# A change to a kernel

A Trainium2 kernel in Tile for eight cores. Each change is traced through the code before it is run; then its result is given, and at the end why.

## The inputs

From the reference program:

~~~python
kernel_name = 'mk_sandwich_d2_jaxref_r8_121982'
~~~

The reference program's inputs, by name, type and shape, before any split over the cores:

~~~text
L0_attn_X: bfloat16 [2, 1024, 128]
L0_attn_W_qkv: bfloat16 [128, 3072]
L0_attn_W_out: bfloat16 [1024, 128]
L0_ffn_norm_weight: bfloat16 [128]
L0_ffn_router_w: bfloat16 [8, 128]
L0_ffn_sw1: bfloat16 [128, 512]
L0_ffn_sb1: bfloat16 [512]
L0_ffn_sw2: bfloat16 [512, 128]
L0_ffn_sb2: bfloat16 [128]
L0_ffn_ew1: bfloat16 [8, 128, 512]
L0_ffn_eb1: bfloat16 [8, 512]
L0_ffn_ew2: bfloat16 [8, 512, 128]
L0_ffn_eb2: bfloat16 [8, 128]
L1_attn_Wq: bfloat16 [2048, 128]
L1_attn_Wk: bfloat16 [2048, 128]
L1_attn_Wv: bfloat16 [2048, 128]
L1_attn_Wo: bfloat16 [128, 2048]
L1_attn_lambda_q1: bfloat16 [8, 128]
L1_attn_lambda_k1: bfloat16 [8, 128]
L1_attn_lambda_q2: bfloat16 [8, 128]
L1_attn_lambda_k2: bfloat16 [8, 128]
L1_attn_rms_scale: bfloat16 [256]
L1_ffn_w1_w: bfloat16 [512, 128]
L1_ffn_w1_s: bfloat16 [512]
L1_ffn_w2_w: bfloat16 [512, 128]
L1_ffn_w2_s: bfloat16 [512]
L1_ffn_h1_w: bfloat16 [512, 512]
L1_ffn_h1_s: bfloat16 [512]
L1_ffn_h2_w: bfloat16 [512, 512]
L1_ffn_h2_s: bfloat16 [512]
L1_ffn_w3_w: bfloat16 [128, 512]
L1_ffn_w3_s: bfloat16 [128]
~~~

## The kernel

This version passes the check below.

~~~python
import math
import concourse.bass as bass
from concourse import mybir
from concourse.masks import make_identity
AF = mybir.ActivationFunctionType
ALU = mybir.AluOpType
BF, F16, F32, I32, U32 = (
    mybir.dt.bfloat16,
    mybir.dt.float16,
    mybir.dt.float32,
    mybir.dt.int32,
    mybir.dt.uint32,
)
LAMBDA_INIT = 0.8 - 0.6 * math.exp(-0.3)
GROUPS = [list(range(8))]
L0_LIMIT = 68.0
L1_LIMIT = 78.0
F16_LIMIT = 3.0e7
def input_shard_spec():
    every = ("core_a", "core_b", "hbm")
    quad = ("core_b", "hbm")
    spec = {
        "L0_attn_X": ("core_a", None, None),
        "L0_attn_W_qkv": (None, quad),
        "L0_attn_W_out": (quad, None),
        "L1_attn_Wo": (None, every),
    }
    for n in ("Wq", "Wk", "Wv", "lambda_q1", "lambda_k1", "lambda_q2", "lambda_k2"):
        spec["L1_attn_" + n] = (every, None)
    return spec
def kernel(tc, ins, outs):
    nc = tc.nc
    V, S, G, T = nc.vector, nc.scalar, nc.gpsimd, nc.tensor
    out = outs[0]
    with (
        tc.tile_pool(name="cst", bufs=1) as cst,
        tc.tile_pool(name="ps", bufs=1, space=bass.MemoryType.PSUM) as ps,
    ):
        cur = {}
        def ptile(tag, shape, dt=F32):
            return ps.tile(shape, dt, name=tag, tag=tag, bufs=2)
        x = cst.tile([128, 8, 128], BF, name="x")
        xin = ins["L0_attn_X"][0].rearrange("(c p) f -> p c f", p=128)
        nc.sync.dma_start(out=x[:, 0:4, :], in_=xin[:, 0:4, :])
        nc.sync.dma_start(out=x[:, 4:8, :], in_=xin[:, 4:8, :])
        W = cst.tile([128, 768], BF, name="W")
        nc.scalar.dma_start(out=W[:], in_=ins["L0_attn_W_qkv"][:, :])
        Wo0 = cst.tile([128, 2, 128], BF, name="Wo0")
        nc.scalar.dma_start(out=Wo0[:], in_=ins["L0_attn_W_out"].rearrange("(j p) f -> p j f", p=128))
        pid_v = nc.vector.partition_id()
        b4 = nc.vector.snap((pid_v // 4) * 4)
        g2 = nc.vector.snap((pid_v % 4) * 2)
        rows = cst.tile([128, 128], BF, name="rows")
        G.memset(rows[:], 0.0)
        layout = [
            (0, 32, ins["L0_ffn_eb1"].rearrange("e (c p) -> (e c) p", p=128)),
            (32, 4, ins["L0_ffn_sb1"].rearrange("(c p) -> c p", p=128)),
            (36, 1, ins["L0_ffn_norm_weight"].rearrange("(c p) -> c p", p=128)),
            (37, 8, ins["L0_ffn_router_w"][:, :]),
            (45, 4, ins["L1_ffn_w1_s"].rearrange("(c p) -> c p", p=128)),
            (49, 4, ins["L1_ffn_w2_s"].rearrange("(c p) -> c p", p=128)),
            (53, 4, ins["L1_ffn_h1_s"].rearrange("(c p) -> c p", p=128)),
            (57, 4, ins["L1_ffn_h2_s"].rearrange("(c p) -> c p", p=128)),
            (61, 1, ins["L1_ffn_w3_s"].rearrange("(c p) -> c p", p=128)),
            (62, 2, ins["L1_attn_rms_scale"].rearrange("(c p) -> c p", p=128)),
            (64, 1, ins["L1_attn_lambda_q1"][:, :]),
            (65, 1, ins["L1_attn_lambda_k1"][:, :]),
            (66, 1, ins["L1_attn_lambda_q2"][:, :]),
            (67, 1, ins["L1_attn_lambda_k2"][:, :]),
        ]
        wq1 = cst.tile([128, 2, 128], BF, name="wq1")
        wk1 = cst.tile([128, 2, 128], BF, name="wk1")
        wv1 = cst.tile([128, 2, 128], BF, name="wv1")
        wo1 = cst.tile([128, 256], BF, name="wo1")
        nc.sync.dma_start(out=wq1[:], in_=ins["L1_attn_Wq"].rearrange("(j p) f -> p j f", p=128))
        nc.sync.dma_start(out=wk1[:], in_=ins["L1_attn_Wk"].rearrange("(j p) f -> p j f", p=128))
        nc.sync.dma_start(out=wv1[:], in_=ins["L1_attn_Wv"].rearrange("(j p) f -> p j f", p=128))
        nc.sync.dma_start(out=wo1[:], in_=ins["L1_attn_Wo"][:, :])
        for i, (r0, n, src) in enumerate(layout):
            nc.sync.dma_start(out=rows[r0 : r0 + n, :], in_=src)
        ew1 = cst.tile([128, 9, 512], BF, name="ew1")
        ew2 = cst.tile([128, 9, 4, 128], BF, name="ew2")
        nc.sync.dma_start(out=ew1[:, 0:8, :], in_=ins["L0_ffn_ew1"].rearrange("e d h -> d e h"))
        nc.sync.dma_start(out=ew1[:, 8, :], in_=ins["L0_ffn_sw1"][:, :])
        for e in range(8):
            nc.sync.dma_start(out=ew2[:, e], in_=ins["L0_ffn_ew2"][e].rearrange("(c p) o -> p c o", p=128))
        nc.sync.dma_start(out=ew2[:, 8], in_=ins["L0_ffn_sw2"].rearrange("(c p) o -> p c o", p=128))
        b2 = cst.tile([9, 128], BF, name="b2")
        nc.sync.dma_start(out=b2[0:8, :], in_=ins["L0_ffn_eb2"][:, :])
        nc.sync.dma_start(out=b2[8:9, :], in_=ins["L0_ffn_sb2"].rearrange("(c p) -> c p", p=128))
        w1n = cst.tile([128, 4, 128], BF, name="w1n")
        w2n = cst.tile([128, 4, 128], BF, name="w2n")
        h1n = cst.tile([128, 4, 512], BF, name="h1n")
        h2n = cst.tile([128, 4, 512], BF, name="h2n")
        w3n = cst.tile([128, 512], BF, name="w3n")
        nc.sync.dma_start(out=w1n[:], in_=ins["L1_ffn_w1_w"].rearrange("(c p) f -> p c f", p=128))
        nc.sync.dma_start(out=w2n[:], in_=ins["L1_ffn_w2_w"].rearrange("(c p) f -> p c f", p=128))
        nc.sync.dma_start(out=h1n[:], in_=ins["L1_ffn_h1_w"].rearrange("(c p) f -> p c f", p=128))
        nc.sync.dma_start(out=h2n[:], in_=ins["L1_ffn_h2_w"].rearrange("(c p) f -> p c f", p=128))
        nc.sync.dma_start(out=w3n[:], in_=ins["L1_ffn_w3_w"][:, :])
        id32 = cst.tile([128, 128], F32, name="id32")
        make_identity(nc, id32[:])
        idb = cst.tile([128, 128], BF, name="idb")
        idh = cst.tile([128, 128], F16, name="idh")
        V.tensor_copy(idb[:], id32[:])
        V.tensor_copy(idh[:], id32[:])
        ident = {F32: id32, BF: idb, F16: idh}
        ones32 = cst.tile([128, 128], F32, name="ones32")
        G.memset(ones32[:], 1.0)
        onesb = cst.tile([128, 1], BF, name="onesb")
        G.memset(onesb[:], 1.0)
        mhalf = cst.tile([128, 8], F32, name="mhalf")
        G.memset(mhalf[:], -0.5)
        bd = cst.tile([128, 128], F32, name="bd")
        G.memset(bd[:], 0.0)
        G.memset(bd[0:64, 0:64], 1.0)
        G.memset(bd[64:128, 64:128], 1.0)
        iota = cst.tile([128, 8], F32, name="iota")
        for e in range(8):
            G.memset(iota[:, e : e + 1], float(e))
        xo = cst.tile([128, 2, 128], BF, name="xo")
        V.tensor_copy(xo[:], x[:, bass.ds(g2, 2), :])
        def rsqrt_into(o, var, eps, n=1):
            t = cur["wk"].tile([128, 8], F32, name="rs_t")
            V.tensor_scalar(out=t[:, 0:n], in0=var, scalar1=1.0, scalar2=eps, op0=ALU.mult, op1=ALU.add)
            G.tensor_tensor(out=o, in0=t[:, 0:n], in1=mhalf[:, 0:n], op=ALU.pow)
        def stats(src, name):
            st = cur["wk"].tile([128, 6], F32, name="bst")
            V.bn_stats(st[:], src)
            mv = cur["wk"].tile([128, 2], F32, name=name)
            V.bn_aggr(mv[:], st[:])
            return mv
        pv = ptile("M", [128, 128], BF)
        T.transpose(pv[:], rows[:], idb[:])
        vec = cst.tile([128, 68], F32, name="vec")
        V.tensor_copy(vec[:], pv[:, 0:68])
        vecb = cst.tile([128, 36], BF, name="vecb")
        V.tensor_copy(vecb[:], pv[:, 0:36])
        nb1 = cst.tile([128, 36], F32, name="nb1")
        V.tensor_scalar(out=nb1[:], in0=vec[:, 0:36], scalar1=-1.0, scalar2=0.0, op0=ALU.mult, op1=ALU.add)
        gam = cst.tile([128, 2], F32, name="gam")
        gF = cst.tile([128, 1], F32, name="gF")
        def l0_guard():
            sq = cur["wk"].tile([128, 768], F32, name="sq", bufs=1)
            acc = cur["wk"].tile([128, 2], F32, name="sqacc")
            S.activation(sq[:], W[:], AF.Square, accum_out=acc[:, 0:1])
            S.activation(sq[:, 0:256], Wo0[:].rearrange("p a b -> p (a b)"), AF.Square, accum_out=acc[:, 1:2])
            pf = ptile("M", [128, 512])
            T.matmul(pf[:, 0:2], lhsT=ones32[:], rhs=acc[:], start=True, stop=True)
            f2 = cur["wk"].tile([128, 2], F32, name="f2")
            V.tensor_scalar(out=f2[:], in0=pf[:, 0:2], scalar1=1e17, scalar2=1.0, op0=ALU.min, op1=ALU.max)
            f1 = cur["wk"].tile([128, 1], F32, name="f1")
            V.tensor_tensor(out=f1[:], in0=f2[:, 0:1], in1=f2[:, 1:2], op=ALU.mult)
            V.tensor_scalar(out=gF[:], in0=f1[:], scalar1=F16_LIMIT, scalar2=0.0, op0=ALU.is_lt, op1=ALU.add)
            pg = ptile("O", [128, 4, 128])
            for p in range(2):
                for i in range(2):
                    w = W[:, p * 384 + i : (p + 1) * 384 : 3]
                    T.matmul(pg[:, 2 * p + i, :], lhsT=w, rhs=w, start=True, stop=True)
            gr = cur["wk"].tile([128, 4, 128], BF, name="gr", bufs=1)
            V.tensor_tensor(out=gr[:], in0=pg[:], in1=bd[:].unsqueeze(1).to_broadcast([128, 4, 128]), op=ALU.mult)
            pm = ptile("O", [128, 4, 128])
            for p in range(2):
                T.matmul(pm[:, p, :], lhsT=gr[:, 2 * p, :], rhs=gr[:, 2 * p + 1, :], start=True, stop=True)
                T.matmul(pm[:, 2 + p, :], lhsT=gr[:, 2 * p + 1, :], rhs=gr[:, 2 * p, :], start=True, stop=True)
            m = cur["wk"].tile([128, 4, 128], F32, name="gm", bufs=1)
            V.tensor_scalar(out=m[:], in0=pm[:], scalar1=1e16, scalar2=-1e16, op0=ALU.min, op1=ALU.max)
            pr = cur["wk"].tile([128, 2, 128], F32, name="gpr", bufs=1)
            V.tensor_tensor(out=pr[:], in0=m[:, 0:2, :], in1=m[:, 2:4, :], op=ALU.mult)
            rs = cur["wk"].tile([128, 2], F32, name="grs")
            V.tensor_reduce(out=rs[:], in_=pr[:], axis=mybir.AxisListType.X, op=ALU.add)
            pt = ptile("M", [128, 512])
            T.matmul(pt[:, 0:2], lhsT=bd[:], rhs=rs[:], start=True, stop=True)
            lim = (L0_LIMIT / (0.125 * 128.0)) ** 4
            V.tensor_scalar(out=gam[:], in0=pt[:, 0:2], scalar1=lim, scalar2=gF[:], op0=ALU.is_lt, op1=ALU.mult)
        def l0_head(DT):
            st = cur["st"].tile([128, 8, 6], F32, name="st0", tag="st0")
            mv = cur["st"].tile([128, 8, 2], F32, name="mv0", tag="mv0")
            rst = cur["st"].tile([128, 8], F32, name="rst0", tag="rst0")
            h = cur["st"].tile([128, 8, 128], DT, name="h0", tag="h0%s" % DT)
            hT = cur["st"].tile([128, 8, 128], DT, name="hT0", tag="hT0%s" % DT)
            for half in range(2):
                cs = range(4 * half, 4 * half + 4)
                sl = slice(4 * half, 4 * half + 4)
                for c in cs:
                    V.bn_stats(st[:, c, :], x[:, c, :])
                for c in cs:
                    V.bn_aggr(mv[:, c, :], st[:, c, :])
                rsqrt_into(rst[:, sl], mv[:, sl, 1], 1e-5, 4)
                pt = ptile("M", [128, 4, 128], DT)
                for c in cs:
                    V.tensor_scalar(out=h[:, c, :], in0=x[:, c, :], scalar1=mv[:, c, 0:1], scalar2=rst[:, c : c + 1], op0=ALU.subtract, op1=ALU.mult)
                    T.transpose(pt[:, c % 4, :], h[:, c, :], ident[DT][:])
                V.tensor_copy(hT[:, sl, :], pt[:])
            return hT
        def exchange(dst, src, pattern, kind):
            with tc.collective(replica_groups=GROUPS, shared_outs=[dst[:]], sems=1) as cc:
                (recv,) = cc.sems
                inc = cc.remote_dma_broadcast_einops(dst[:], src, remote_sem=recv, **{kind: pattern})
                cc.wait_inc(recv, inc, acquire=[dst[:]])
        def network(safe):
            D0 = F32 if safe else F16
            D1 = F32 if safe else BF
            sfx = "s" if safe else "f"
            hT = l0_head(D0)
            if safe:
                Wd = cur["st"].tile([128, 768], F32, name="W32")
                V.tensor_copy(Wd[:], W[:])
                Wod = cur["st"].tile([128, 2, 128], F32, name="Wo32")
                V.tensor_copy(Wod[:], Wo0[:])
            else:
                Wd, Wod = W, Wo0
            KT = [cur["st"].tile([128, 8, 128], D0, name="KT", tag="KT%d%s" % (p, sfx)) for p in range(2)]
            QT = [[cur["st"].tile([128, 4, 128], D0, name="QT", tag="QT%d%d%s" % (p, r, sfx)) for r in range(2)] for p in range(2)]
            Va = cur["st"].tile([128, 8, 4, 65], D0, name="Va", tag="Va" + sfx)
            G.memset(Va[:, :, :, 64:65], 1.0)
            hTr = hT[:].rearrange("d (g r) t -> d r g t", r=2)
            def scaled(o, i, g, eng):
                if safe:
                    V.tensor_copy(o, i)
                elif eng == "v":
                    V.tensor_scalar(out=o, in0=i, scalar1=g, scalar2=0.0, op0=ALU.mult, op1=ALU.add)
                else:
                    S.activation(o, i, AF.Copy, scale=g)
            def kproj(p):
                for half in range(2):
                    pk = ptile("M", [128, 4, 128])
                    T.matmul(pk[:], lhsT=Wd[:, p * 384 + 1 : (p + 1) * 384 : 3], rhs=hT[:, 4 * half : 4 * half + 4, :], start=True, stop=True)
                    scaled(KT[p][:, 4 * half : 4 * half + 4, :], pk[:], gF[:], "s" if half else "v")
            def qproj(p, r):
                pk = ptile("O", [128, 4, 128])
                T.matmul(pk[:], lhsT=Wd[:, p * 384 : (p + 1) * 384 : 3], rhs=hTr[:, r], start=True, stop=True)
                scaled(QT[p][r][:], pk[:], gam[:, p : p + 1], "s")
            def vproj(c2):
                pk = ptile("O", [128, 2, 256])
                for i in range(2):
                    T.matmul(pk[:, i, :], lhsT=hT[:, 2 * c2 + i, :], rhs=Wd[:, 2:768:3], start=True, stop=True)
                scaled(Va[:, 2 * c2 : 2 * c2 + 2, :, 0:64], pk[:].rearrange("p i (h d) -> p i h d", h=4), gF[:], "v" if c2 % 2 else "s")
            def attn0(p, r):
                On = cur["wk"].tile([128, 4, 128], D0, name="On", tag="On" + sfx)
                Os = [ptile("O", [128, 4, 65]) for j in range(2)]
                if not safe:
                    for c in range(8):
                        s = ptile("S", [128, 2, 512])
                        for j in range(2):
                            hs = slice(64 * j, 64 * j + 64)
                            T.matmul(s[:, j, :], lhsT=KT[p][hs, c, :], rhs=QT[p][r][hs], start=True, stop=True)
                        pt = cur["pp"].tile([128, 2, 512], BF, name="P0", tag="P", bufs=26)
                        S.activation(pt[:], s[:], AF.Exp, scale=0.125)
                        for j in range(2):
                            for g in range(4):
                                T.matmul(Os[j][:, g, :], lhsT=pt[:, j, g * 128 : (g + 1) * 128], rhs=Va[:, c, 2 * p + j, :],
                                         start=(c == 0 and g == 0), stop=(c == 7), skip_group_check=True)
                else:
                    for j in range(2):
                        hs = slice(64 * j, 64 * j + 64)
                        for g in range(4):
                            pT = safe_probs(lambda s, n: T.matmul(s[:, n, :], lhsT=QT[p][r][hs, g, :], rhs=KT[p][hs, 4 * n : 4 * n + 4, :], start=True, stop=True), 0.125)
                            for c in range(8):
                                T.matmul(Os[j][:, g, :], lhsT=pT[:, c, :], rhs=Va[:, c, 2 * p + j, :], start=(c == 0), stop=(c == 7))
                for j in range(2):
                    rl = cur["wk"].tile([128, 4], F32, name="rl0")
                    V.reciprocal(rl[:], Os[j][:, :, 64])
                    V.tensor_tensor(out=On[:, :, 64 * j : 64 * j + 64], in0=Os[j][:, :, 0:64], in1=rl[:].unsqueeze(2).to_broadcast([128, 4, 64]), op=ALU.mult)
                pt = ptile("M", [128, 4, 128], D0)
                for g in range(4):
                    T.transpose(pt[:, g, :], On[:, g, :], ident[D0][:])
                OT = cur["wk"].tile([128, 4, 128], D0, name="OT", tag="OT%d%s" % (p, sfx))
                V.tensor_copy(OT[:], pt[:])
                return OT
            def safe_probs(score, scale):
                s = ptile("S", [128, 2, 512])
                for n in range(2):
                    score(s, n)
                m = cur["wk"].tile([128, 1], F32, name="m")
                V.tensor_reduce(out=m[:], in_=s[:].rearrange("p a b -> p (a b)"), axis=mybir.AxisListType.X, op=ALU.max)
                nm = cur["wk"].tile([128, 1], F32, name="nm")
                V.tensor_scalar(out=nm[:], in0=m[:], scalar1=-scale, scalar2=0.0, op0=ALU.mult, op1=ALU.add)
                e = cur["wk"].tile([128, 8, 128], F32, name="e")
                S.activation(e[:].rearrange("p a b -> p (a b)"), s[:].rearrange("p a b -> p (a b)"), AF.Exp, scale=scale, bias=nm[:])
                pT = cur["wk"].tile([128, 8, 128], F32, name="pT")
                for n in range(2):
                    pt = ptile("M", [128, 4, 128])
                    for c in range(4):
                        T.transpose(pt[:, c, :], e[:, 4 * n + c, :], id32[:])
                    V.tensor_copy(pT[:, 4 * n : 4 * n + 4, :], pt[:])
                return pT
            def round0(r):
                OT = [attn0(p, r) for p in range(2)]
                po = ptile("M", [128, 4, 128])
                for g in range(4):
                    for p in range(2):
                        T.matmul(po[:, g, :], lhsT=OT[p][:, g, :], rhs=Wod[:, p, :], start=(p == 0), stop=(p == 1))
                snd = cur["wk"].tile([128, 8, 128], D0, name="snd", tag="snd" + sfx, bufs=1)
                G.memset(snd[:], 0.0)
                V.tensor_copy(snd[:, bass.ds(b4, 4), :], po[:])
                rcv = cur["wk"].tile([128, 8, 128], D0, name="rcv", tag="rcv" + sfx, bufs=1)
                exchange(rcv, snd[:], "R p S f -> S p R f", "rearrange")
                t2 = cur["wk"].tile([128, 4, 128], F32, name="t2", bufs=1)
                V.tensor_tensor(out=t2[:], in0=rcv[:, 0:4, :], in1=rcv[:, 4:8, :], op=ALU.add)
                V.tensor_tensor(out=t2[:, 0:2, :], in0=t2[:, 0:2, :], in1=t2[:, 2:4, :], op=ALU.add)
                o = cur["wk"].tile([128, 128], F32, name="o0")
                V.tensor_tensor(out=o[:], in0=t2[:, 0, :], in1=t2[:, 1, :], op=ALU.add)
                return o
            def residual(xin_, o, name):
                mv = stats(o, "mv_r")
                rs = cur["wk"].tile([128, 1], F32, name="rs_r")
                rsqrt_into(rs[:], mv[:, 1:2], 1e-5)
                t = cur["wk"].tile([128, 128], F32, name="ln_t")
                V.tensor_scalar(out=t[:], in0=o, scalar1=mv[:, 0:1], scalar2=rs[:], op0=ALU.subtract, op1=ALU.mult)
                xn = cur["wk"].tile([128, 128], F32, name=name)
                V.tensor_tensor(out=xn[:], in0=t[:], in1=xin_, op=ALU.add)
                return xn
            def ffn0(r, o):
                x1 = residual(xo[:, r, :], o[:], "x1")
                mv = stats(x1[:], "mv_n")
                rs = cur["wk"].tile([128, 1], F32, name="rs_n")
                t = cur["wk"].tile([128, 1], F32, name="rs_nt")
                V.tensor_scalar(out=t[:], in0=mv[:, 1:2], scalar1=1.0 + 1e-8, scalar2=1e-13, op0=ALU.mult, op1=ALU.add)
                G.tensor_tensor(out=rs[:], in0=t[:], in1=mhalf[:, 0:1], op=ALU.pow)
                n = cur["wk"].tile([128, 128], F32, name="n0")
                V.tensor_scalar(out=n[:], in0=x1[:], scalar1=mv[:, 0:1], scalar2=rs[:], op0=ALU.subtract, op1=ALU.mult)
                pn = ptile("M", [128, 512])
                T.transpose(pn[:, 0:128], n[:], id32[:])
                nTb = cur["wk"].tile([128, 128], BF, name="nTb")
                V.tensor_scalar(out=nTb[:], in0=pn[:, 0:128], scalar1=vec[:, 36:37], scalar2=0.0, op0=ALU.mult, op1=ALU.add)
                nT = cur["wk"].tile([128, 128], F32, name="nT")
                V.tensor_scalar(out=nT[:], in0=pn[:, 0:128], scalar1=vec[:, 36:37], scalar2=0.0, op0=ALU.mult, op1=ALU.add)
                pl = ptile("M", [128, 512])
                T.matmul(pl[:, 0:8], lhsT=nT[:], rhs=vec[:, 37:45], start=True, stop=True)
                z = cur["wk"].tile([128, 8], F32, name="z")
                V.tensor_scalar(out=z[:], in0=pl[:, 0:8], scalar1=-1.0, scalar2=80.0, op0=ALU.mult, op1=ALU.min)
                ez = cur["wk"].tile([128, 8], F32, name="ez")
                S.activation(ez[:], z[:], AF.Exp)
                pr = cur["wk"].tile([128, 8], F32, name="pr")
                V.tensor_scalar(out=pr[:], in0=ez[:], scalar1=1.0, scalar2=0.0, op0=ALU.add, op1=ALU.add)
                V.reciprocal(pr[:], pr[:])
                mx = cur["wk"].tile([128, 8], F32, name="mx")
                V.max(out=mx[:], in_=pr[:])
                ix = cur["wk"].tile([128, 8], U32, name="ix")
                V.max_index(out=ix[:], in_max=mx[:], in_values=pr[:])
                ixf = cur["wk"].tile([128, 2], F32, name="ixf")
                V.tensor_copy(ixf[:], ix[:, 0:2])
                sm = cur["wk"].tile([128, 1], F32, name="sm")
                V.tensor_tensor(out=sm[:], in0=mx[:, 0:1], in1=mx[:, 1:2], op=ALU.add)
                V.tensor_scalar(out=sm[:], in0=sm[:], scalar1=1e-6, scalar2=0.0, op0=ALU.add, op1=ALU.add)
                V.reciprocal(sm[:], sm[:])
                ws = cur["wk"].tile([128, 2], F32, name="ws")
                V.tensor_scalar(out=ws[:], in0=mx[:, 0:2], scalar1=sm[:], scalar2=0.0, op0=ALU.mult, op1=ALU.add)
                cb = cur["wk"].tile([128, 9], F32, name="cb")
                c2 = cur["wk"].tile([128, 8], F32, name="c2")
                G.memset(cb[:, 8:9], 1.0)
                V.tensor_scalar(out=c2[:], in0=iota[:], scalar1=ixf[:, 1:2], scalar2=ws[:, 1:2], op0=ALU.is_equal, op1=ALU.mult)
                V.tensor_scalar(out=cb[:, 0:8], in0=iota[:], scalar1=ixf[:, 0:1], scalar2=ws[:, 0:1], op0=ALU.is_equal, op1=ALU.mult)
                V.tensor_tensor(out=cb[:, 0:8], in0=cb[:, 0:8], in1=c2[:], op=ALU.add)
                pc = ptile("M", [128, 512])
                T.transpose(pc[0:9, 0:128], cb[:], id32[:])
                cT = cur["wk"].tile([9, 128], F32, name="cT")
                V.tensor_copy(cT[:], pc[0:9, 0:128])
                acc = None
                for e in range(9):
                    if e % 4 == 0:
                        eo = ptile("O", [128, 4, 128])
                    ph = ptile("M", [128, 4, 128])
                    for c in range(4):
                        T.matmul(ph[:, c, :], lhsT=ew1[:, e, c * 128 : (c + 1) * 128], rhs=nTb[:], start=True, stop=True)
                    hb = cur["wk"].tile([128, 4, 128], BF, name="hb", tag="hb", bufs=4)
                    V.tensor_tensor(out=hb[:], in0=ph[:], in1=nb1[:, 4 * e : 4 * e + 4].unsqueeze(2).to_broadcast([128, 4, 128]), op=ALU.max)
                    for c in range(4):
                        T.matmul(eo[:, e % 4, :], lhsT=hb[:, c, :], rhs=ew2[:, e, c, :], start=(c == 0), stop=(c == 3 and e < 8))
                    if e == 8:
                        T.matmul(eo[:, 0, :], lhsT=cT[:], rhs=cbias[:], start=False, stop=True)
                    na = cur["wk"].tile([128, 128], F32, name="facc", tag="facc", bufs=3)
                    if e == 0:
                        V.tensor_scalar(out=na[:], in0=eo[:, 0, :], scalar1=cb[:, 0:1], scalar2=0.0, op0=ALU.mult, op1=ALU.add)
                    else:
                        V.scalar_tensor_tensor(out=na[:], in0=eo[:, e % 4, :], scalar=cb[:, e : e + 1], in1=acc[:], op0=ALU.mult, op1=ALU.add)
                    acc = na
                x2 = residual(x1[:], acc[:], "x2%d" % r)
                mv = stats(x2[:], "mv_n")
                rs = cur["wk"].tile([128, 1], F32, name="rs_n")
                rsqrt_into(rs[:], mv[:, 1:2], 1e-5)
                src = cur["st"].tile([128, 2, 128], D1, name="src1", tag="src1%d%s" % (r, sfx))
                V.tensor_scalar(out=src[:, 0, :], in0=x2[:], scalar1=mv[:, 0:1], scalar2=rs[:], op0=ALU.subtract, op1=ALU.mult)
                pt = ptile("M", [128, 4, 128], D1)
                T.transpose(pt[:, 0, :], src[:, 0, :], ident[D1][:])
                V.tensor_copy(src[:, 1, :], pt[:, 0, :])
                dst = cur["wk"].tile([128, 8, 2, 128], D1, name="ag1", tag="ag1" + sfx, bufs=1)
                exchange(dst, src[:], "R p a f -> S p R a f", "repeat")
                hk = cur["st"].tile([128, 4, 129], D1, name="hk", tag="hk%d%s" % (r, sfx))
                hkT = cur["st"].tile([128, 4, 128], D1, name="hkT", tag="hkT%d%s" % (r, sfx))
                G.memset(hk[:, :, 128:129], 1.0)
                V.tensor_copy(hk[:, :, 0:128], dst[:, bass.ds(b4, 4), 0, :])
                V.tensor_copy(hkT[:], dst[:, bass.ds(b4, 4), 1, :])
                return x2, src, hk, hkT
            def maps(A, h):
                return A[:, h]
            def l1_q(r, src, com):
                q = []
                for mq in range(4):
                    pq = ptile("M", [128, 4, 128])
                    for i in range(4):
                        m = 4 * mq + i
                        T.matmul(pq[:, i, :], lhsT=com[:, m // 2, (m % 2) * 128 : (m % 2) * 128 + 128], rhs=src[:, 1, :], start=True, stop=True)
                    qt = cur["st"].tile([128, 4, 128], D1, name="q1", tag="q1%d%d%s" % (r, mq, sfx))
                    V.tensor_copy(qt[:], pq[:])
                    q.append(qt)
                return q
            sc1 = 1.0 / math.sqrt(128.0)
            def l1_probs(r, q, hkT, kb, oct_, P):
                for g in range(4):
                    s = ptile("S", [128, 2, 512])
                    for j in range(2):
                        T.matmul(s[:, j, :], lhsT=hkT[:, g, :], rhs=q[2 * oct_ + j][:], start=True, stop=True)
                    pt = cur["pp"].tile([128, 8, 128], BF, name="P1", tag="P", bufs=26)
                    S.activation(pt[:].rearrange("p a b -> p (a b)"), s[:].rearrange("p a b -> p (a b)"), AF.Exp, scale=sc1)
                    P[oct_, 4 * kb + g] = pt
            def l1_out(r, hks, hkTs, q, P, com, lam, x2):
                acc = None
                for oct_ in range(2):
                    Un = cur["wk"].tile([128, 4, 128], D1, name="Un", tag="Un" + sfx)
                    for hh in range(4):
                        h = 4 * oct_ + hh
                        U = ptile("O", [128, 2, 129])
                        for i in range(2):
                            if safe:
                                qm = q[h // 2][:, (2 * h + i) % 4, :]
                                pT = safe_probs(lambda s, n: T.matmul(s[:, n, :], lhsT=qm, rhs=hkTs[n][:], start=True, stop=True), sc1)
                            for c in range(8):
                                l = pT[:, c, :] if safe else P[oct_, c][:, 2 * hh + i, :]
                                T.matmul(U[:, i, :], lhsT=l, rhs=hks[c // 4][:, c % 4, :], start=(c == 0), stop=(c == 7))
                        rl = cur["wk"].tile([128, 2], F32, name="rl1")
                        V.reciprocal(rl[:], U[:, :, 128])
                        rl2 = cur["wk"].tile([128, 1], F32, name="rl2")
                        V.tensor_tensor(out=rl2[:], in0=rl[:, 1:2], in1=lam[:, h : h + 1], op=ALU.mult)
                        t = cur["wk"].tile([128, 128], F32, name="u2")
                        V.tensor_scalar(out=t[:], in0=U[:, 1, 0:128], scalar1=rl2[:], scalar2=0.0, op0=ALU.mult, op1=ALU.add)
                        V.scalar_tensor_tensor(out=Un[:, hh, :], in0=U[:, 0, 0:128], scalar=rl[:, 0:1], in1=t[:], op0=ALU.mult, op1=ALU.subtract)
                    pt = ptile("M", [128, 4, 128], D1)
                    for hh in range(4):
                        T.transpose(pt[:, hh, :], Un[:, hh, :], ident[D1][:])
                    UT = cur["wk"].tile([128, 4, 128], D1, name="UT", tag="UT" + sfx)
                    V.tensor_copy(UT[:], pt[:])
                    pg = ptile("M", [128, 4, 128])
                    for hh in range(4):
                        T.matmul(pg[:, hh, :], lhsT=com[:, 4 * oct_ + hh, 256:384], rhs=UT[:, hh, :], start=True, stop=True)
                    TU = cur["wk"].tile([128, 4, 128], D1, name="TU", tag="TU" + sfx)
                    V.tensor_tensor(out=TU[:], in0=pg[:], in1=UT[:], op=ALU.mult)
                    pm = ptile("M", [128, 512])
                    one = ones32[:, 0:1] if safe else onesb[:]
                    for hh in range(4):
                        T.matmul(pm[:, hh : hh + 1], lhsT=TU[:, hh, :], rhs=one, start=True, stop=True)
                    ms = cur["wk"].tile([128, 4], F32, name="ms")
                    V.tensor_scalar(out=ms[:], in0=pm[:, 0:4], scalar1=1.0 / 256.0, scalar2=1e-5, op0=ALU.mult, op1=ALU.add)
                    rr = cur["wk"].tile([128, 4], F32, name="rr")
                    G.tensor_tensor(out=rr[:], in0=ms[:], in1=mhalf[:, 0:4], op=ALU.pow)
                    pb = ptile("M", [128, 4, 128])
                    for hh in range(4):
                        T.matmul(pb[:, hh, :], lhsT=UT[:, hh, :], rhs=com[:, 4 * oct_ + hh, 384:512], start=True, stop=True)
                    for hh in range(4):
                        na = cur["wk"].tile([128, 128], F32, name="facc", tag="facc", bufs=3)
                        if acc is None:
                            V.tensor_scalar(out=na[:], in0=pb[:, hh, :], scalar1=rr[:, hh : hh + 1], scalar2=0.0, op0=ALU.mult, op1=ALU.add)
                        else:
                            V.scalar_tensor_tensor(out=na[:], in0=pb[:, hh, :], scalar=rr[:, hh : hh + 1], in1=acc[:], op0=ALU.mult, op1=ALU.add)
                        acc = na
                return residual(x2[:], acc[:], "x3")
            def ffn1(r, x3):
                mv = stats(x3[:], "mv_n")
                rs = cur["wk"].tile([128, 1], F32, name="rs_n")
                rsqrt_into(rs[:], mv[:, 1:2], 1e-5)
                h3 = cur["wk"].tile([128, 128], BF, name="h3")
                V.tensor_scalar(out=h3[:], in0=x3[:], scalar1=mv[:, 0:1], scalar2=rs[:], op0=ALU.subtract, op1=ALU.mult)
                pt = ptile("M", [128, 4, 128], BF)
                T.transpose(pt[:, 0, :], h3[:], idb[:])
                h3T = cur["wk"].tile([128, 128], BF, name="h3T")
                V.tensor_copy(h3T[:], pt[:, 0, :])
                pa = ptile("M", [128, 4, 128])
                pc = ptile("M", [128, 4, 128])
                for c in range(4):
                    T.matmul(pa[:, c, :], lhsT=w1T[:, c * 128 : (c + 1) * 128], rhs=h3T[:], start=True, stop=True)
                for c in range(4):
                    T.matmul(pc[:, c, :], lhsT=w2T[:, c * 128 : (c + 1) * 128], rhs=h3T[:], start=True, stop=True)
                th = cur["wk"].tile([128, 4, 128], F32, name="th", bufs=1)
                S.activation(th[:], pa[:], AF.Tanh, scale=0.5)
                gg = cur["wk"].tile([128, 4, 128], F32, name="gg", bufs=1)
                V.scalar_tensor_tensor(out=gg[:], in0=th[:], scalar=1.0, in1=pa[:], op0=ALU.add, op1=ALU.mult)
                hb = cur["wk"].tile([128, 4, 128], BF, name="hb1")
                V.scalar_tensor_tensor(out=hb[:], in0=gg[:], scalar=0.5, in1=pc[:], op0=ALU.mult, op1=ALU.mult)
                for wT in (h1T, h2T):
                    pa = ptile("M", [128, 4, 128])
                    for oc in range(4):
                        for ic in range(4):
                            T.matmul(pa[:, oc, :], lhsT=wT[:, ic, oc * 128 : (oc + 1) * 128], rhs=hb[:, ic, :], start=(ic == 0), stop=(ic == 3))
                    hb = cur["wk"].tile([128, 4, 128], BF, name="hb2")
                    S.activation(hb[:], pa[:], AF.Gelu)
                po = ptile("M", [128, 512])
                for ic in range(4):
                    T.matmul(po[:, 0:128], lhsT=hb[:, ic, :], rhs=w3T[:, ic, :], start=(ic == 0), stop=(ic == 3))
                mv = stats(po[:, 0:128], "mv_r")
                rs = cur["wk"].tile([128, 1], F32, name="rs_r")
                rsqrt_into(rs[:], mv[:, 1:2], 1e-5)
                t = cur["wk"].tile([128, 128], F32, name="ln_t")
                V.tensor_scalar(out=t[:], in0=po[:, 0:128], scalar1=mv[:, 0:1], scalar2=rs[:], op0=ALU.subtract, op1=ALU.mult)
                x4 = cur["wk"].tile([128, 128], BF, name="x4")
                V.tensor_tensor(out=x4[:], in0=t[:], in1=x3[:], op=ALU.add)
                fin = cur["wk"].tile([128, 8, 128], BF, name="fin", bufs=1)
                exchange(fin, x4[:], "R p f -> S p R f", "repeat")
                nc.sync.dma_start(out=out.rearrange("b (g k p) f -> k p (b g) f", k=2, p=128)[r], in_=fin[:])
            if not safe:
                l0_guard()
            kproj(0)
            qproj(0, 0)
            for c2 in range(4):
                vproj(c2)
            kproj(1)
            qproj(1, 0)
            qproj(0, 1)
            qproj(1, 1)
            o = [None, None]
            o[0] = round0(0)
            if not safe:
                prep_ffn0()
            com, lam = prep_l1(safe)
            b = [None, None]
            b[0] = ffn0(0, o[0])
            o[1] = round0(1)
            if not safe:
                prep_ffn1()
            q = [None, None]
            P = [{}, {}]
            q[0] = l1_q(0, b[0][1], com)
            if not safe:
                for oct_ in range(2):
                    l1_probs(0, q[0], b[0][3], 0, oct_, P[0])
            b[1] = ffn0(1, o[1])
            hks, hkTs = (b[0][2], b[1][2]), (b[0][3], b[1][3])
            q[1] = l1_q(1, b[1][1], com)
            for r in range(2):
                if not safe:
                    for oct_ in range(2):
                        for kb in range(r == 0, 2):
                            l1_probs(r, q[r], hkTs[kb], int(kb), oct_, P[r])
            for r in range(2):
                x3 = l1_out(r, hks, hkTs, q[r], P[r], com, lam, b[r][0])
                ffn1(r, x3)
        cbias = cst.tile([9, 128], F32, name="cbias")
        def prep_ffn0():
            z = cst.tile([128, 36, 9], BF, name="zb")
            G.memset(z[:], 0.0)
            for e in range(9):
                G.tensor_copy(z[:, 4 * e : 4 * e + 4, e], vecb[:, 4 * e : 4 * e + 4])
            pb = ptile("M", [128, 512])
            for e in range(9):
                for c in range(4):
                    T.matmul(pb[0:9, 0:128], lhsT=z[:, 4 * e + c, :], rhs=ew2[:, e, c, :], start=(e == 0 and c == 0), stop=(e == 8 and c == 3))
            V.tensor_tensor(out=cbias[:], in0=pb[0:9, 0:128], in1=b2[:], op=ALU.add)
        flag = {}
        def prep_l1(safe):
            D1 = F32 if safe else BF
            sfx = "s" if safe else "f"
            NW = 514 if safe else 520
            cs = cur["st"].tile([128, NW], D1, name="cs", tag="cs" + sfx)
            if safe:
                wq = cur["st"].tile([128, 2, 128], F32, name="wq32")
                wk_ = cur["st"].tile([128, 2, 128], F32, name="wk32")
                wv = cur["st"].tile([128, 2, 128], F32, name="wv32")
                wo = cur["st"].tile([128, 256], F32, name="wo32")
                for d, s in ((wq, wq1), (wk_, wk1), (wv, wv1), (wo, wo1)):
                    V.tensor_copy(d[:], s[:])
            else:
                wq, wk_, wv, wo = wq1, wk1, wv1, wo1
            idn = ident[D1]
            pw = ptile("M", [128, 4, 128], D1)
            for e in range(2):
                T.transpose(pw[:, e, :], wo[:, e * 128 : (e + 1) * 128], idn[:])
            rsc = cur["wk"].tile([128, 2], F32, name="rsc")
            V.tensor_scalar(out=rsc[:], in0=vec[:, 62:64], scalar1=1.0 - LAMBDA_INIT, scalar2=0.0, op0=ALU.mult, op1=ALU.add)
            woT = cur["wk"].tile([128, 2, 128], D1, name="woT", tag="woT" + sfx, bufs=1)
            V.tensor_tensor(out=woT[:], in0=pw[:, 0:2, :], in1=rsc[:].unsqueeze(2).to_broadcast([128, 2, 128]), op=ALU.mult)
            pa = ptile("M", [128, 4, 128])
            for m in range(2):
                T.matmul(pa[:, m, :], lhsT=wq[:, m, :], rhs=wk_[:, m, :], start=True, stop=True)
            for e in range(2):
                T.matmul(pa[:, 2, :], lhsT=wv[:, e, :], rhs=wv[:, e, :], start=(e == 0), stop=(e == 1))
            for e in range(2):
                T.matmul(pa[:, 3, :], lhsT=wv[:, e, :], rhs=woT[:, e, :], start=(e == 0), stop=(e == 1))
            V.tensor_copy(cs[:, 256:512], pa[:, 2:4, :].rearrange("p a b -> p (a b)"))
            ll = cur["wk"].tile([128, 2], F32, name="ll")
            V.tensor_tensor(out=ll[:], in0=vec[:, 64:68:2], in1=vec[:, 65:68:2], op=ALU.mult)
            pl = ptile("M", [128, 512])
            T.matmul(pl[:, 0:2], lhsT=ones32[:], rhs=ll[:], start=True, stop=True)
            le = cur["wk"].tile([128, 2], F32, name="le")
            V.tensor_scalar(out=le[:], in0=pl[:, 0:2], scalar1=38.0, scalar2=0.0, op0=ALU.min, op1=ALU.add)
            ex = cur["wk"].tile([128, 2], F32, name="lex")
            S.activation(ex[:], le[:], AF.Exp)
            tail = cs[:, 512:514] if safe else cs[:, 512:516].bitcast(F32)
            V.tensor_scalar(out=tail[:, 0:1], in0=ex[:, 0:1], scalar1=ex[:, 1:2], scalar2=LAMBDA_INIT, op0=ALU.subtract, op1=ALU.add)
            if safe:
                V.tensor_copy(cs[:, 0:256], pa[:, 0:2, :].rearrange("p a b -> p (a b)"))
            else:
                a = cur["wk"].tile([128, 2, 128], BF, name="A", bufs=1)
                V.tensor_scalar(out=a[:], in0=pa[:, 0:2, :], scalar1=500.0, scalar2=-500.0, op0=ALU.min, op1=ALU.max)
                pn = ptile("M", [128, 4, 128])
                for m in range(2):
                    T.matmul(pn[:, m, :], lhsT=a[:, m, :], rhs=a[:, m, :], start=True, stop=True)
                n1 = cur["wk"].tile([128, 2, 128], BF, name="N1", bufs=1)
                V.tensor_copy(n1[:], pn[:, 0:2, :])
                pn2 = ptile("M", [128, 4, 128])
                for m in range(2):
                    T.matmul(pn2[:, m, :], lhsT=n1[:, m, :], rhs=n1[:, m, :], start=True, stop=True)
                n2 = cur["wk"].tile([128, 2, 128], F32, name="N2", bufs=1)
                V.tensor_copy(n2[:], pn2[:, 0:2, :])
                n3 = cur["wk"].tile([128, 2, 128], F32, name="N3", bufs=1)
                V.tensor_tensor(out=n3[:], in0=n2[:], in1=n2[:], op=ALU.mult)
                rs = cur["wk"].tile([128, 2], F32, name="grs1")
                V.tensor_reduce(out=rs[:], in_=n3[:], axis=mybir.AxisListType.X, op=ALU.add)
                pt = ptile("M", [128, 512])
                T.matmul(pt[:, 0:2], lhsT=ones32[:], rhs=rs[:], start=True, stop=True)
                g1 = cur["wk"].tile([128, 2], F32, name="g1")
                lim = (L1_LIMIT / (128.0 / math.sqrt(128.0))) ** 8
                V.tensor_scalar(out=g1[:], in0=pt[:, 0:2], scalar1=lim, scalar2=0.0, op0=ALU.is_lt, op1=ALU.add)
                V.tensor_tensor(out=cs[:, 0:256].rearrange("p (a b) -> p a b", a=2), in0=a[:], in1=g1[:].unsqueeze(2).to_broadcast([128, 2, 128]), op=ALU.mult)
                ok = cur["wk"].tile([128, 2], F32, name="ok")
                V.tensor_tensor(out=ok[:], in0=gam[:], in1=g1[:], op=ALU.mult)
                V.tensor_tensor(out=tail[:, 1:2], in0=ok[:, 0:1], in1=ok[:, 1:2], op=ALU.mult)
                G.memset(cs[:, 516:520], 0.0)
            com = cur["st"].tile([128, 8, NW], D1, name="com", tag="com" + sfx)
            exchange(com, cs[:], "R p f -> S p R f", "repeat")
            lam = cur["st"].tile([128, 8], F32, name="lam", tag="lam" + sfx)
            tails = com[:, :, 512:514] if safe else com[:, :, 512:516].bitcast(F32)
            V.tensor_copy(lam[:], tails[:, :, 0])
            if not safe:
                oks = cur["wk"].tile([128, 8], F32, name="oks")
                V.tensor_copy(oks[:], tails[:, :, 1])
                om = cur["wk"].tile([128, 1], F32, name="om")
                V.tensor_reduce(out=om[:], in_=oks[:], axis=mybir.AxisListType.X, op=ALU.min)
                pt = ptile("M", [128, 512])
                T.matmul(pt[0:1, 0:1], lhsT=om[:], rhs=ones32[:, 0:1], start=True, stop=True)
                fi = cst.tile([1, 1], I32, name="fi")
                V.tensor_scalar(out=fi[:], in0=pt[0:1, 0:1], scalar1=127.5, scalar2=0.0, op0=ALU.is_lt, op1=ALU.add)
                flag["t"] = fi
            return com, lam
        w1T = cst.tile([128, 512], BF, name="w1T")
        w2T = cst.tile([128, 512], BF, name="w2T")
        h1T = cst.tile([128, 4, 512], BF, name="h1T")
        h2T = cst.tile([128, 4, 512], BF, name="h2T")
        w3T = cst.tile([128, 4, 128], BF, name="w3T")
        def prep_ffn1():
            for n, c0, k, dst in ((w1n, 45, 4, w1T), (w2n, 49, 4, w2T)):
                sc = cur["wk"].tile([128, 4, 128], BF, name="wsc")
                G.tensor_tensor(out=sc[:], in0=n[:], in1=vec[:, c0 : c0 + 4].unsqueeze(2).to_broadcast([128, 4, 128]), op=ALU.mult)
                pt = ptile("M", [128, 4, 128], BF)
                for c in range(4):
                    T.transpose(pt[:, c, :], sc[:, c, :], idb[:])
                V.tensor_copy(dst[:], pt[:].rearrange("p a b -> p (a b)"))
            for n, c0, dst in ((h1n, 53, h1T), (h2n, 57, h2T)):
                for oc in range(4):
                    sc = cur["wk"].tile([128, 4, 128], BF, name="wsc")
                    G.tensor_scalar(out=sc[:].rearrange("p a b -> p (a b)"), in0=n[:, oc, :], scalar1=vec[:, c0 + oc : c0 + oc + 1], scalar2=0.0, op0=ALU.mult, op1=ALU.add)
                    pt = ptile("M", [128, 4, 128], BF)
                    for ic in range(4):
                        T.transpose(pt[:, ic, :], sc[:, ic, :], idb[:])
                    V.tensor_copy(dst[:, :, oc * 128 : (oc + 1) * 128], pt[:])
            sc = cur["wk"].tile([128, 4, 128], BF, name="wsc")
            G.tensor_scalar(out=sc[:].rearrange("p a b -> p (a b)"), in0=w3n[:], scalar1=vec[:, 61:62], scalar2=0.0, op0=ALU.mult, op1=ALU.add)
            pt = ptile("M", [128, 4, 128], BF)
            for ic in range(4):
                T.transpose(pt[:, ic, :], sc[:, ic, :], idb[:])
            V.tensor_copy(w3T[:], pt[:])
        with (
            tc.tile_pool(name="fst", bufs=1) as cur["st"],
            tc.tile_pool(name="fwk", bufs=2) as cur["wk"],
            tc.tile_pool(name="fpp", bufs=1) as cur["pp"],
        ):
            network(False)
        v = nc.values_load(flag["t"][0:1, 0:1], min_val=0, max_val=1)
        with tc.If(v != 0):
            with (
                tc.tile_pool(name="sst", bufs=1) as cur["st"],
                tc.tile_pool(name="swk", bufs=1) as cur["wk"],
            ):
                network(True)
~~~

## The check

Each version is built for the chip and then run in the instruction-level simulator with its race detector on. The run must end, and the outputs must be finite and agree with the reference within bounds. A version can fail by a data race, a semaphore race, a deadlock, NaN or inf, wrong values, a read of memory that it has not written, or a refusal by the build. The simulator fills memory that was never written with NaN and refuses most reads of bytes that still belong to an earlier tile. Tile gives a tile its slot at its first write; tiles of one tag take their slots in the order in which the code first writes them, while other ready work may be reordered; a deadlock over slots is found when the kernel is built.

## Change 1, to the kernel above

~~~diff
--- before.py
+++ after.py
@@ -13,8 +13,8 @@
 )
 LAMBDA_INIT = 0.8 - 0.6 * math.exp(-0.3)
 GROUPS = [list(range(8))]
-L0_LIMIT = 68.0
-L1_LIMIT = 78.0
+L0_LIMIT = 6.0
+L1_LIMIT = 7.0
 F16_LIMIT = 3.0e7
 def input_shard_spec():
     every = ("core_a", "core_b", "hbm")
~~~

### Trace

1. The diff has one hunk. `L0_LIMIT` goes from 68.0 to 6.0 and `L1_LIMIT` from 78.0 to 7.0. Each is read once: in `l0_guard` as `lim = (L0_LIMIT / (0.125 * 128.0)) ** 4`, and in `prep_l1` as `lim = (L1_LIMIT / (128.0 / math.sqrt(128.0))) ** 8`. Both become `scalar1` immediates of an `is_lt`. No tile, tag, shape, bank, semaphore or instruction changes.

2. New immediates. L0: 68/16 = 4.25, to the fourth 326; now 0.375, to the fourth 0.0198. L1: 78/11.31 = 6.89, to the eighth about 5.1e6; now 0.619, to the eighth about 0.0215. All are ordinary fp32 values on the same VectorE instructions, so the build sees nothing different in kind.

3. What do the guards write when they fail? `gam` becomes 0, so `scaled(QT[p][r][:], pk[:], gam[:, p : p + 1], "s")` gives Q = 0 and every L0 exponential is 1. `g1` = 0 zeroes `cs[:, 0:256]`, so L1 exponentials are 1 as well. Sums are 1024, reciprocals finite. The fast network stays finite but wrong. `ok` = `gam` * `g1` = 0 goes to `tail[:, 1:2]`. That closes NaN on the fast path.

4. Does every core take the same branch? `exchange(com, cs[:], ...)` gives every core all eight tails, `om` is the minimum per partition, and the matmul with ones sums 128 of them. All ok gives 128, not below 127.5, so the flag is 0; any failed core gives 0, so the flag is 1. Every core agrees, and no core waits alone in a collective.

5. Are the guards likely to fail now? The weight scale is not printed. With entries of std 1/sqrt(128), each head's Gram matrix has mean eigenvalue 1, the trace of (GqGk)^2 is about 64 * 2 = 128, against 326 before and 0.0198 now. For L1 the sum of eighth powers of singular values is about 128 * 55 = 7040, against 5.1e6 before and 0.0215 now. A plain Frobenius bound would give about 128 in both layers, over 68 and 78; the use of higher-power bounds suits weights of this size. Weights near 0.02 would still pass the guards (bounds about 2.8 and 1.8). Tripping is the likelier case, though it rests on the unseen scale.

6. With the flag 1, `network(True)` runs. The tiles from `cst` that it skips preparing are already written: `cbias` by `prep_ffn0()`, `w1T` to `w3T` by `prep_ffn1()`, `gF` and `gam` unused since `scaled` does `V.tensor_copy(o, i)`. `l1_probs` is skipped and `safe_probs` fills `pT`, so the `pp` pool is not needed. In `attn0` each `g` finishes its c = 0..7 chain before the next `start`, so a cleared bank harms no open group.

7. Is each byte sent by the safe `prep_l1` written? `NW = 514`, `cs` is a new F32 tile [128, 514] in `sst`. Writers: `cs[:, 256:512]` from `pa[:, 2:4, :]`; `cs[:, 0:256]` from `pa[:, 0:2, :]`; `tail = cs[:, 512:514]` gets only `tail[:, 0:1]`, column 512. The write of `tail[:, 1:2]` stands in the `else` branch, with `G.memset(cs[:, 516:520], 0.0)`. Column 513 has no writer when `safe` is true.

8. Does anything read column 513? `exchange(com, cs[:], "R p f -> S p R f", "repeat")` sends the full 514 columns. So 128 words that this tile never wrote are read by the broadcast. `sst` opens after `fst`, `fwk` and `fpp` close, so the bytes are old tiles' or NaN. That `lam` uses only `tails[:, :, 0]` does not undo the read by the DMA. The fast variant covers all: 0:512, 512:516 as two F32 words, 516:520.

9. Remaining: other sends in the safe path. `snd` is memset in full, `src` has both halves written, `x4` is whole. Only `cs` has a hole. The passing version builds this same code and does not run it, so the fault could stay hidden.

10. Weighing: the constants are harmless themselves, but likely turn the fallback on in all cores. The fallback then reads the unwritten column 513 in its first `com` exchange, before any safe output is written. The forecast is a refused read there; a pass remains if the drawn weights are small enough for both guards.

Verdict before the run: it reads memory that it has not written, or goes out of bounds (chance of passing: 30 in 100).

### Result

The version read memory that it had not written, or went out of bounds.

~~~text
concourse.bass_interp.WorkerFailure: Worker process crashed during simulation: 1 (exit code 1), 2 (exit code 1), 3 (exit code 1), 4 (exit code 1), 5 (exit code 1), 6 (exit code 1), 7 (exit code 1), 8 (exit code 1)
Worker 1 raised RuntimeError: Attempt to read data for sbuf tensor cs_3109 (id: 526) accessed memory that's potentially conflicting with
- q1_1592 (line 405, id: 277)
(The other workers' errors are in this 
~~~

## Trying a fix

Steps 7 and 8 found this fault. `cs_3109` is the float32 `cs` of the safe `prep_l1`, whose unwritten column 513 the `com` exchange reads; the bytes conflict with `q1_1592`, a fast-network tile. All eight workers crashed; the message is cut after worker 1. Zeroing that column keeps both limits.

~~~diff
--- before.py
+++ after.py
@@ -599,4 +599,5 @@
             if safe:
                 V.tensor_copy(cs[:, 0:256], pa[:, 0:2, :].rearrange("p a b -> p (a b)"))
+                G.memset(cs[:, 513:514], 0.0)
             else:
                 a = cur["wk"].tile([128, 2, 128], BF, name="A", bufs=1)
~~~

With the memset, columns 0:256, 256:512, 512 and 513 of `cs` all have writers before `exchange(com, cs[:], ...)`, and no tile grows. Nothing reads column 513 of `com` for a value. The remaining risk is a second fault later in the safe network, which runs past this exchange for the first time. Its other sends, `snd`, `src` and `x4`, are written whole, and its arithmetic is float32 with the row maximum subtracted, so a pass is likely. Chance of passing: 85 in 100.

The patched version passed the check.

The pass confirms that the safe network, which the lower limits lead into, runs to its end with right values; the patched version was not run on a chip. The patch cures the fault and gives up nothing of the change. The forecast's "its arithmetic is float32 with the row maximum subtracted" is false in part: `nTb`, `hb`, `h3` and `x4` stay bfloat16, and only the `safe_probs` exponentials subtract a maximum. Sending a 513-column `cs`, with `tail` and `tails` cut to match, should also do (not run).

## Why change 1 failed

The deciding rule is the check's: most reads of bytes that still belong to an earlier tile are refused, this exchange's read of `cs` among them, whether or not a receiver uses them. Before the change the flag was 0, since that version passed with the same hole in its safe arm: the arm that holds this read was built and not taken.

By the code, only the checker objects: `lam` takes `tails[:, :, 0]`, and `tails[:, :, 1]` is read only when `safe` is false. Stale words would travel on a chip and be used by nothing (not run).

The trace in hindsight. Steps 7 and 8 decided it. Step 4 is false in "any failed core gives 0": `gam` is per head, because `bd` sums 64 partitions, so one failing head zeroes only 64 entries of `om` and the sum is 64. The flag is 1 either way, so nothing else moves. The constants recount correctly: 326, 0.0198, 5.1e6, 0.0215. Step 5 rested on the unseen weight scale; the result settles that at least one guard tripped, not which. Step 8 left open "old tiles' or NaN"; it was an old tile. The pass bears out step 9, that `cs` was the one hole among the safe sends.

To carry over. When a changed limit sends the run into a fallback that was built but not taken, check that every range read or sent there has been written in full in that variant, even columns no receiver uses.
